# A change to a kernel

A Trainium2 kernel in raw Bass. Each change is traced through the code before it is run; then its result is given, and at the end why.

## The inputs

From the reference program:

~~~python
kernel_name = 'mk_gnn_resnorm_d4_gnn_r32_0ce99b'
~~~

The reference program's inputs, by name, type and shape:

~~~text
x: float32 [3125, 128]
src: int32 [50000]
dst: int32 [50000]
edge_attr_128: float32 [50000, 128]
edge_attr_4: float32 [50000, 4]
edge_attr_8: float32 [50000, 8]
edge_type_32: int32 [50000]
node_type_16: int32 [3125]
L0_gnn_Wk: float32 [2, 16, 128, 128]
L0_gnn_Wq: float32 [2, 16, 128, 128]
L0_gnn_Wv: float32 [2, 16, 128, 128]
L0_gnn_Wa: float32 [2, 16, 128, 128]
L0_gnn_Watt: float32 [2, 8, 32, 16, 16]
L0_gnn_Wmsg: float32 [2, 8, 32, 16, 16]
L0_gnn_pri: float32 [2, 8, 32]
L0_gnn_skip: float32 [2, 16]
L0_gnn_ln_g: float32 [2, 128]
L0_gnn_ln_b: float32 [2, 128]
L0_gnn_ff_w: float32 [128, 128]
L0_gnn_ff_b: float32 [128]
L1_gnn_We: float32 [128, 128]
L1_gnn_be: float32 [128]
L1_gnn_W1: float32 [256, 128]
L1_gnn_b1: float32 [128]
L1_gnn_W2: float32 [128, 128]
L1_gnn_b2: float32 [128]
L2_gnn_W_up_s: float32 [32, 32]
L2_gnn_W_up_v: float32 [32, 32]
L2_gnn_A1: float32 [8, 64]
L2_gnn_b1: float32 [64]
L2_gnn_A2: float32 [64, 64]
L2_gnn_b2: float32 [64]
L2_gnn_A3: float32 [64, 128]
L2_gnn_W_out_s: float32 [64, 32]
L2_gnn_W_out_v: float32 [64, 32]
L3_gnn_W1: float32 [128, 128]
L3_gnn_b1: float32 [128]
L3_gnn_g1: float32 [128]
L3_gnn_bt1: float32 [128]
L3_gnn_W2: float32 [128, 128]
L3_gnn_b2: float32 [128]
L3_gnn_g2: float32 [128]
L3_gnn_bt2: float32 [128]
~~~

## The kernel

This version passes the check below. Parts that the changes do not touch are left out, as marked.

~~~python
# ... lines 1 to 7 stand in the diff
P = 128
N, E = 3125, 50000
NT = -(-N // P)
NP = NT * P
W = 512
# ... lines 13 to 16 left out
NC = NP // CH
TILES = EP // P
STREAMS, BLOCK, SEEK = 56, 8, 8
TURNS, BLOCKS = TILES // STREAMS, STREAMS // BLOCK
EARLY_TURNS = 13
SEEKS = (range(13, 30), range(30, TILES // SEEK))
COUNTS = {"qkv0": range(0, 24), "tab0": range(24, 152), "att0": range(152, 176), "upd0": range(176, 196),
          "qkv1": range(196, 220), "tab1": range(220, 348), "att1": range(348, 372), "upd1": range(372, TILES)}
EXT = N + 1
# ... lines 26 to 31 stand in the diff
PIECES = 16
FIRST_WIPES = 12
EARLY_WIPES = 21
# ... lines 35 to 38 left out
CHUNK = 4
# ... lines 40 to 45 left out
    def sb(self, name, shape, dt=F32):
        return self.stack.enter_context(self.nc.sbuf_tensor(f"{self.tag}_{name}", shape, dt))
    def ps(self, name, shape=(P, W)):
        return self.stack.enter_context(self.nc.psum_tensor(f"{self.tag}_{name}", list(shape), F32))
    def sem(self, name):
        s = self.nc.alloc_semaphore(f"{self.tag}_{name}")
        self.sems.append(s)
        return s
# ... lines 54 to 77 left out
def at(q, k, d):
    return q + (k + d) // 4, (k + d) % 4
def linked(eng, sem):
    return linked_from(eng, sem, 0)
def linked_from(eng, sem, begins):
    done = [begins]
    def link(ins):
        done[0] += 1
        ins.then_inc(sem, 1)
        eng.wait_ge(sem, done[0])
    return link
def constants(nc, K):
    with Stage(nc, "cst") as s:
# ... lines 91 to 93 left out
        head, tile, part = s.sb("head", [P, P], I32), s.sb("tile", [P, HS], I32), s.sb("part", [P, 1], I32)
        headf, tilef = s.sb("headf", [P, P]), s.sb("tilef", [P, HS])
        low, high = s.sb("low", [P, 1], I32), s.sb("high", [P, 1], I32)
# ... lines 97 to 99 left out
        def _(pool):
# ... lines 101 to 115 left out
            link(nc.gpsimd.iota(part[:, :], pattern=[[0, 1]], base=0, channel_multiplier=1))
# ... lines 117 to 120 left out
        def _(dve):
            dve.wait_ge(made, 15)
            done = [15]
            def link(ins):
# ... lines 125 to 130 stand in the diff
            link(nc.vector.tensor_scalar(high[:, :], part[:, :], 3, None, ALU.arith_shift_right))
            link(nc.vector.tensor_copy(lowf[:, :], low[:, :]))
            link(nc.vector.tensor_copy(highf[:, :], high[:, :]))
# ... lines 134 to 137 left out
def prepare(nc, K, D, hx, w):
    C = EP // P
    with Stage(nc, "idx") as s:
        searchable, typed, loaded, tiles_in, fetched, wiper, formed, opened, made = (
            s.sem(x) for x in ("searchable", "typed", "loaded", "tiles_in", "fetched", "wiper", "formed", "opened", "made"))
        marked, ranked, counted, celled, degreed, sought = (
            s.sem(x) for x in ("marked", "ranked", "counted", "celled", "degreed", "sought"))
# ... lines 145 to 147 left out
        based, placed_rows, kinded, alphaed, gated, numbered, blank, sent, filled, rows_in = (
            s.sem(x) for x in ("based", "placed_rows", "kinded", "alphaed", "gated", "numbered", "blank", "sent", "filled", "rows_in"))
# ... lines 150 to 153 left out
        bias = s.sb("bias", [P, C], BF16)
# ... lines 155 to 184 left out
        bank, shift, place, base, kind, alpha = (s.ps(x) for x in ("bank", "shift", "place", "base", "kind", "alpha"))
        S = search_space(s)
# ... lines 187 to 190 left out
        def _(sp):
            sp.wait_ge(wiper, 1)
            for i in range(2):
                part = slice(i * SLOTS // 2, (i + 1) * SLOTS // 2)
                sp.dma_start(slots_d[:, part, :], K.zero[:, 0:SLOTS // 2 * ROW].rearrange("p (t d) -> p t d", d=ROW)).then_inc(blank, 16)
# ... lines 196 to 200 left out
        def _(act):
# ... lines 202 to 218 left out
            act.dma_start(D.start_bias.rearrange("(p c) -> p c", p=P), bias[:, :]).then_inc(marks_out, 16)
# ... lines 220 to 223 left out
            nc.scalar.activation(K.rank_own[:, :, :].rearrange("p j g -> p (j g)"), bank[:, 0:TILES], ACT.Copy).then_inc(kept, 1)
# ... lines 225 to 227 left out
            for l in range(LAYERS):
                nc.scalar.activation(gates[:, l, :], gate[:, l:l + 1].broadcast_to([NTYPES, P]), ACT.Copy).then_inc(gated, 1)
            load_projection(nc, K, D, act, 0, w)
            act.wait_ge(degreed, 1)
            with nc.allow_non_contiguous_dma(reason="one number of each node"):
                act.dma_start(D.degree.rearrange("(t p) -> p t", p=P), K.degree[:, :]).then_inc(stored, 16)
# ... lines 234 to 238 left out
        def _(pool):
            nc.gpsimd.iota(node_i[:, :], pattern=[[P, NT]], base=0, channel_multiplier=1).then_inc(fetched, 1)
            nc.gpsimd.memset(K.zero[:, :], 0.0).then_inc(wiper, 1)
            nc.gpsimd.iota(ids[:, :], pattern=[[1, SLOTS]], base=0, channel_multiplier=0).then_inc(numbered, 1)
# ... lines 243 to 267 left out
        def _(pe):
# ... lines 269 to 286 left out
            pe.wait_ge(counted, 1)
# ... lines 288 to 293 left out
        def _(dve):
# ... lines 295 to 328 left out
            dve.wait_ge(numbered, 2)
# ... lines 330 to 364 left out
            dve.sem_inc(counted, 1)
# ... lines 366 to 384 left out
            for i in range(EARLY_TURNS):
                search(nc, K, dve, S, i, i)
            dve.wait_ge(filled, 16)
# ... lines 388 to 399 stand in the diff
        sp.dma_start(rows[:, i * WIPE:(i + 1) * WIPE], K.zero[:, 0:WIPE]).then_inc(K.cleared, 16)
def load_chunks(nc, K, D, sp):
    short, whole = (G - (CHUNKS - 1) * CHUNK) * J * HEADS, (CHUNKS - 1) * CHUNK * W
# ... lines 403 to 407 left out
def search_space(s):
    S = Names()
    S.sought, S.weighed, S.counted, S.placed = (s.sem(x) for x in ("s_sought", "s_weighed", "s_counted", "s_placed"))
    S.seek = [s.ps(f"seek{u}") for u in range(2)]
    S.equal = [s.sb(f"equal{u}", [P, P]) for u in range(2)]
    S.found, S.again, S.away = (s.sb(x, [P, SEEK]) for x in ("found", "again", "away"))
    return S
def lay_cells(nc, K, pe, S, i, turn):
    half = SEEK // 2
    for h in range(2):
        if i >= 1:
            pe.wait_ge(S.weighed, (2 * (i - 1) + h + 1) * half)
        for j in range(half):
            col = turn * SEEK + h * half + j
            last = nc.tensor.transpose(S.seek[h][:, j * P:(j + 1) * P], K.cell[:, col:col + 1].broadcast_to([P, P]), K.ident[:, :])
        last.then_inc(S.sought, 1)
def search(nc, K, dve, S, i, turn):
    half = SEEK // 2
    for k in range(SEEK):
        col = turn * SEEK + k
        if k % half == 0:
            dve.wait_ge(S.sought, 2 * i + k // half + 1)
        if k == 0 and i >= 1:
            dve.wait_ge(S.counted, 5 * i)
        if i * SEEK + k >= 2:
            dve.wait_ge(S.weighed, i * SEEK + k - 1)
        nc.vector.scalar_tensor_tensor(S.equal[k % 2][:, :], S.seek[k // half][:, k % half * P:(k % half + 1) * P],
                                       K.cell[:, col:col + 1], K.before[:, :], ALU.is_equal, ALU.mult,
# ... lines 436 to 442 stand in the diff
    nc.vector.tensor_tensor(S.away[:, :], K.spare[:, turn * SEEK % STREAMS:turn * SEEK % STREAMS + SEEK], K.cell[:, part], ALU.subtract).then_inc(S.counted, 1)
    dve.wait_ge(S.counted, 5 * i + 3)
    nc.vector.tensor_tensor(S.away[:, :], S.away[:, :], S.again[:, :], ALU.mult).then_inc(S.counted, 1)
    dve.wait_ge(S.counted, 5 * i + 4)
    nc.vector.tensor_tensor(S.away[:, :], S.away[:, :], K.cell[:, part], ALU.add).then_inc(S.counted, 1)
    dve.wait_ge(S.counted, 5 * i + 5)
    nc.vector.tensor_copy(K.place[:, part], S.away[:, :]).then_inc(S.placed, 1)
# ... lines 450 to 455 left out
def project(nc, K, D, l, hx, w, wk, wv, rows, outs, seeks, turns):
    M = 3 * P
    n, tiles, RO = SLOTS // J, -(-NT // J), 4
    with Stage(nc, f"qkv{l}") as s:
# ... lines 460 to 466 left out
        acc = [s.ps(f"acc{j}") for j in range(J)]
# ... lines 468 to 470 left out
        S = search_space(s)
# ... lines 472 to 492 left out
        def _(pool):
            nc.gpsimd.memset(wk[:, :, :], 0.0).then_inc(w_zeroed, 1)
            nc.gpsimd.memset(wv[:, :, :], 0.0).then_inc(w_zeroed, 1)
            if l == 0:
                pool.wait_ge(K.wiped, 16 * (3 * NT - 1))
# ... lines 498 to 540 left out
        def _(act):
            def turn_out(k):
# ... lines 543 to 545 left out
                nc.scalar.activation(turn[k % 2][:, :], flip[k % 2][:, :], ACT.Copy).then_inc(copied, 1)
# ... lines 547 to 572 left out
def update(nc, K, D, l, hx, store, next_w, turns):
# ... lines 574 to 576 left out
    with Stage(nc, f"upd{l}") as s:
# ... lines 578 to 580 left out
        less, mixed, counted, summed, rooted, over, shifted, normed, graded, stored = (
# ... lines 582 to 595 left out
        acc = [s.ps(f"acc{u}") for u in range(2)]
        STACK, R, FEATS = P // 16, 2, 4
# ... lines 598 to 614 left out
        def part(k):
# ... lines 616 to 701 left out
        def _(act):
# ... lines 703 to 727 left out
            def root(r):
                act.wait_ge(summed, HALF * (r + 1))
                nc.scalar.activation(sd[:, half(r)], mv[:, half(r), 1:2].rearrange("p j o -> p (j o)"), ACT.Sqrt,
                                     bias=K.eps[:, 0:1]).then_inc(rooted, 1)
# ... lines 732 to 824 left out
def first_rows(nc, K, D, tag, x, out):
    with Stage(nc, tag) as s:
# ... lines 827 to 830 left out
        h_turned, h_copied, mapped, added, counted, summed, rooted, over, normed = (
# ... lines 832 to 845 left out
        acc, res = ([s.ps(f"{x}{u}") for u in range(2)] for x in ("acc", "res"))
# ... lines 847 to 874 left out
        def _(pe):
# ... lines 876 to 896 left out
            def join(k):
# ... lines 898 to 910 left out
                for j in range(m):
                    at = slice(j * P, (j + 1) * P)
# ... lines 913 to 927 left out
        def _(act):
# ... lines 929 to 938 left out
            for k in range(n):
# ... lines 940 to 953 left out
                nc.scalar.activation(sd[u][:, 0:m], mv[u][:, 0:m, 1:2].rearrange("p j o -> p (j o)"), ACT.Sqrt,
                                     bias=K.eps[:, 0:1]).then_inc(rooted, 1)
# ... lines 956 to 1011 left out
def next_rows(nc, K, D, tag, x, cols=None, weight=None, through=None, rows=None, scale=None, dram=None, final=None):
    with Stage(nc, tag) as s:
        n = -(-NT // J)
        sums_in = [s.sem(f"sums_in{k}") for k in range(n)]
        loaded, mapped, split, held, added, counted, summed, rooted, over, normed = (
# ... lines 1017 to 1029 left out
        acc, res = ([s.ps(f"{x}{u}") for u in range(2)] for x in ("acc", "res"))
# ... lines 1031 to 1103 left out
        def _(act):
            def copy_x(k):
# ... lines 1106 to 1109 left out
                nc.scalar.activation(x_turn[u][:, 0:size], x_flip[u][:, 0:size], ACT.Copy).then_inc(x_copied, 1)
            for k in range(n + 1):
                if k >= 1 and through is not None:
                    copy_x(k - 1)
                if k < n:
# ... lines 1115 to 1118 left out
                    nc.scalar.activation(sd[u][:, 0:m], mv[u][:, 0:m, 1:2].rearrange("p j o -> p (j o)"), ACT.Sqrt,
                                         bias=K.eps[:, 0:1]).then_inc(rooted, 1)
# ... lines 1121 to 1126 left out
        def _(dve):
# ... lines 1128 to 1148 left out
            for k in range(n):
# ... lines 1150 to 1164 left out
                last.then_inc(counted, 1)
                dve.wait_ge(counted, k + 1)
# ... lines 1167 to 1174 left out
                nc.vector.reciprocal(rs[u][:, 0:m], sd[u][:, 0:m]).then_inc(over, 1)
# ... lines 1176 to 1178 left out
                if k >= 1 and through is not None:
                    keep(k - 1)
            if through is not None:
                keep(n - 1)
def adjacency(nc, K, D, tag, rows, out, spare, low_part, relu_bias=None, prepare=None, residual=None, residual_bias=None):
    R = 4
    with Stage(nc, tag) as s:
# ... lines 1186 to 1192 stand in the diff
        span_high, span_low, marks = s.sb("span_high", [STREAMS, P], F32R), s.sb("span_low", [STREAMS, P], F32R), s.sb("marks", [STREAMS, N + N % 2], F32R)
        topped, halved, spanned = s.sem("topped"), s.sem("halved"), s.sem("spanned")
        col = s.sb("col", [P, 1])
        n = -(-N // W)
        acc = [s.ps(f"acc{c}") for c in range(n)]
        ext = s.ps("ext")
        zeroed, weights_in, made = s.sem("zeroed"), s.sem("weights_in"), s.sem("made")
        up, *down = prepare or (None,)
        tmp = [s.sb(f"tmp{i}", [P, 32]) for i in range(2)]
        bias_in, biased, root_made, scale_made, scale_out = (
            s.sem(x) for x in ("bias_in", "biased", "root_made", "scale_made", "scale_out"))
        next_bias = s.sb("next_bias", [P, P])
        root = s.sb("root", [P, NT])
        out_scale = 1.0 / (10.0 * (2 * 32) ** 0.5)
        matrix = D.matrix[0:NP * AW, :].rearrange("(t p c) o -> t p (c o)", p=P, c=AW)
        block = s.block()
        def part(c):
            return slice(c * W, min(N, c * W + W))
# ... lines 1211 to 1224 stand in the diff
                if i == R - 1 and residual is not None:
                    sp.dma_start(next_bias[:, :], residual_bias.partition_broadcast(P)).then_inc(bias_in, 16)
                if i == R and prepare is not None:
                    sp.wait_ge(scale_made, 1)
                    with nc.allow_non_contiguous_dma(reason="one number of each node"):
                        sp.dma_start(D.scale.rearrange("(t p) -> p t", p=P), K.isd_rows[:, :]).then_inc(scale_out, 16)
                if i == R - 1 and prepare is not None:
# ... lines 1232 to 1240 left out
            if prepare is not None:
                sp.wait_ge(scale_out, 16)
        @block.gpsimd
        def _(pool):
            nc.gpsimd.iota(ids, pattern=[[1, N + N % 2]], base=0, channel_multiplier=0).then_inc(numbered, 1)
            nc.gpsimd.memset(out[:, N:NP], 0.0).then_inc(padded, 1)
            pool.wait_ge(padded, 1)
            if prepare is not None:
                for m in (up, *down, *tmp):
                    nc.gpsimd.memset(m[:, :], 0.0).then_inc(zeroed, 1)
        @block.tensor
# ... lines 1252 to 1264 stand in the diff
                    last.then_inc(ended, 1)
                for own in (high, low):
                    for c in range(n):
                        if i == NT - 1 and own is low and c == 0:
                            pe.wait_ge(taken, 1)
                            nc.tensor.transpose(ext[0:STREAMS, P:2 * P], ends[:, :], K.ident[:, :]).then_inc(tipped, 1)
                        last = add(i, c, own)
                last.then_inc(used, 1)
            pe.wait_ge(copied, 1)
            pe.wait_ge(hot, 1)
            for c in range(n):
                m = even(c).stop - even(c).start
                nc.tensor.matmul(acc[c][:, 0:m], span_high[:, :], marks[:, even(c)], start=False, stop=False)
# ... lines 1278 to 1295 stand in the diff
                link(nc.vector.tensor_scalar(down[0][0:32, 0:32], tmp[0][0:32, :], out_scale, None, ALU.mult))
                for i in range(3):
                    blk = slice(32 + 32 * i, 64 + 32 * i)
# ... lines 1299 to 1304 stand in the diff
            nc.vector.tensor_copy(span_high[:, :], ext[0:STREAMS, P:2 * P]).then_inc(spanned, 1)
            dve.wait_ge(spanned, 1)
            nc.vector.tensor_tensor(span_low[:, :], ext[0:STREAMS, P:2 * P], span_high[:, :].bitcast(F32), ALU.subtract).then_inc(copied, 1)
            if relu_bias is None:
                for c in range(n):
                    dve.wait_ge(summed, c + 1)
                    nc.vector.tensor_tensor(out[:, part(c)], acc[c][:, 0:part(c).stop - part(c).start], K.isd[:, part(c)],
                                            ALU.mult).then_inc(done, 1)
# ... lines 1313 to 1322 stand in the diff
                    nc.scalar.activation(out[:, part(c)], acc[c][:, 0:part(c).stop - part(c).start], ACT.Relu,
                                         bias=col[:, 0:1]).then_inc(done, 1)
def count_tiles(nc, K, D, pool, tiles, added):
    for n, col in enumerate(tiles):
# ... lines 1327 to 1329 left out
        nc.gpsimd.indirect_dma_start(D.matrix, bass.IndirectOffsetOnAxis(ap=K.place[:, col:col + 1], axis=0),
                                     K.count[:, col:col + 1], None, compute_op=ALU.add).then_inc(added[b % BLOCKS], 16)
# ... lines 1332 to 1334 left out
def relation_table(nc, K, D, tag, wk, wv, key, value, query, turns, mark_chunks):
    Q = 4
    with Stage(nc, tag) as s:
# ... lines 1338 to 1341 left out
        part = [s.sb(f"part{q}", [P, RELS // Q, 2 * P]) for q in range(Q)]
# ... lines 1343 to 1368 left out
        def _(sp):
            sp.dma_start(D.query_nodes.rearrange("(t p) d -> p t d", p=P), query[:, :, 0:P]).then_inc(query_out, 16)
            def tile(t):
                for q in range(Q):
                    sp.wait_ge(evac_low, t * 8 + 2 * q + 2)
                    sp.wait_ge(evac_high, t * 8 + 2 * q + 2)
                    sp.dma_start(table[bass.ds(t, 1), :, q * 8:q * 8 + 8, :].rearrange("t p r d -> (t p) r d"),
                                 part[q][:, :, :]).then_inc(stored[q], 16)
# ... lines 1377 to 1403 left out
        def _(act):
            def load(t, u):
                if not (isinstance(t, int) and t < 2):
                    act.wait_ge(product, (t - 1) * 16)
                nc.scalar.activation(kv[u][:, 0, :], key[:, bass.ds(t * P, P)], ACT.Copy).then_inc(node_in, 1)
                nc.scalar.activation(kv[u][:, 1, :], value[:, bass.ds(t * P, P)], ACT.Copy).then_inc(node_in, 1)
            def tile(t, u):
                for c in range(8):
# ... lines 1412 to 1416 left out
                    nc.scalar.activation(quad_columns(c // 2, 2 + c % 2),
                                         bank[c // 2 % 2 * 4 + 2 + c % 2][:, :].rearrange("p (n r d) -> p n r d", n=2, d=QUAD),
                                         ACT.Copy).then_inc(evac_high, 1)
# ... lines 1420 to 1436 left out
def attention(nc, K, D, tag, l, spare, turns):
# ... lines 1438 to 1440 left out
    with Stage(nc, tag) as s:
# ... lines 1442 to 1455 left out
        bias, same = K.chunk_bias, K.chunk_same
# ... lines 1457 to 1484 left out
        decay, share, own, past, peer, mine, less_own = (x[:, 0:TILES] for x in hall[3:10])
# ... lines 1486 to 1611 left out
        def _(act):
# ... lines 1613 to 1626 left out
            def weigh(h):
# ... lines 1628 to 1631 left out
                at = h % CHUNK * J * HEADS
# ... lines 1633 to 1685 left out
        def _(dve):
# ... lines 1687 to 1692 left out
            def score(g):
# ... lines 1694 to 1703 left out
                at = g % CHUNK * J * HEADS
                nc.vector.tensor_reduce(logit[c % 2][:, at:at + J * HEADS], prod[g % 2][:, :, :].rearrange("p j (n d) -> p (j n) d", d=HS),
                                        AX.X, ALU.add).then_inc(reduced, 1)
            def find_top(c):
                n, u = width(c), c % 2
                at = slice(c * P, (c + 1) * P)
# ... lines 1710 to 1713 left out
                nc.vector.tensor_tensor_scan(rise[0:n, :], bias[0:n, at], pt[u][0:n, 0:P], -BIG, ALU.add, ALU.max).then_inc(rising, 1)
# ... lines 1715 to 1717 left out
                nc.vector.tensor_tensor_scan(top[u][0:n, ::-1], bias[0:n, after][:, ::-1], rise[0:n, ::-1], -BIG, ALU.add, ALU.max).then_inc(topped, 1)
# ... lines 1719 to 1722 left out
            def count_up(c):
                n, u = width(c), c % 2
                at = slice(c * P, (c + 1) * P)
# ... lines 1726 to 1729 left out
                nc.vector.tensor_tensor_scan(tally[u][0:n, 1, :], same[0:n, at], weight[u][0:n, :], 0.0, ALU.mult, ALU.add).then_inc(tallied, 1)
# ... lines 1731 to 1739 left out
            def share_out(h):
# ... lines 1741 to 1744 left out
                at = h % CHUNK * J * HEADS
# ... lines 1746 to 1791 left out
            for i, (here, run) in enumerate(((first_sum, run_sum), (first_den, run_den))):
                nc.vector.tensor_tensor(here, here, own, ALU.mult).then_inc(opened, 1)
# ... lines 1794 to 1807 left out
def graph_layers(nc, K, D, tag, x, first, sums, normal, low_part, diagonal):
    R = 4
    with Stage(nc, tag) as s:
        cells_in = [s.sem(f"cells_in{r}") for r in range(R)]
        used, ended, taken, tipped, copied, summed, evened, counted, pooled, rooted, coined = (
# ... lines 1813 to 1819 stand in the diff
        lows = [low_part[:, :].rearrange("p (t d) -> p t d", d=P), s.sb("low1", [P, NT, P], F32R)]
        span_high, span_low, marks = s.sb("span_high", [STREAMS, P], F32R), s.sb("span_low", [STREAMS, P], F32R), s.sb("marks", [STREAMS, N + N % 2], F32R)
        topped, halved, spanned = s.sem("topped"), s.sem("halved"), s.sem("spanned")
        ends = s.sb("ends", [P, STREAMS])
        n, steps = -(-N // W), -(-NT // J)
# ... lines 1825 to 1830 left out
        acc = [s.ps(f"acc{c}") for c in range(n)]
        ext = s.ps("ext")
        matrix = D.matrix[0:NP * AW, :].rearrange("(t p c) o -> t p (c o)", p=P, c=AW)
        block = s.block()
        def part(c):
            return slice(c * W, min(N, c * W + W))
        def whole(c):
# ... lines 1838 to 1844 stand in the diff
            return acc[n - 2 + k % 2]
        @block.sync
        def _(sp):
            for l in range(2):
                for i, v in enumerate(D.l3[l][1:]):
                    sp.dma_start(cols[:, l, i:i + 1], v.rearrange("(p o) -> p o", o=1)).then_inc(cols_in, 16)
# ... lines 1851 to 1857 stand in the diff
                        sp.dma_start(next_shift[:, :], D.l3[1][3].partition_broadcast(P)).then_inc(shift_in, 16)
        @block.gpsimd
        def _(pool):
            nc.gpsimd.iota(ids, pattern=[[1, N + N % 2]], base=0, channel_multiplier=0).then_inc(numbered, 1)
            nc.gpsimd.memset(sums[:, N:NP], 0.0).then_inc(padded, 1)
            pool.wait_ge(padded, 1)
        @block.tensor
        def _(pe):
            def add(l, i, own, c):
                m = even(c).stop - even(c).start
                if l and i == 0 and own is highs[l]:
# ... lines 1869 to 1884 stand in the diff
                        last.then_inc(ended, 1)
                    for own in (highs[l], lows[l]):
                        for c in range(n):
                            if i == NT - 1 and own is lows[l] and c == 0:
                                pe.wait_ge(taken, l + 1)
                                nc.tensor.transpose(ext[0:STREAMS, P:2 * P], ends[:, :], K.ident[:, :]).then_inc(tipped, 1)
                            last = add(l, i, own, c)
                    last.then_inc(used, 1)
                pe.wait_ge(copied, l + 1)
                pe.wait_ge(hot, 1)
                for c in range(n):
                    m = even(c).stop - even(c).start
                    nc.tensor.matmul(acc[c][:, 0:m], span_high[:, :], marks[:, even(c)], start=False, stop=False)
                    nc.tensor.matmul(acc[c][:, 0:m], span_low[:, :], marks[:, even(c)], start=False, stop=True).then_inc(summed, 1)
                if l == 0:
                    pe.wait_ge(weight_in, 16)
                    pe.wait_ge(evened, n)
                    for k in range(steps):
# ... lines 1903 to 1907 left out
                                                    weight[:, :], start=True, stop=True)
                        last.then_inc(mapped, 1)
        @block.scalar
# ... lines 1911 to 1918 stand in the diff
                act.wait_ge(padded, 1)
                for c in range(n):
                    if l == 0:
                        nc.scalar.activation(normal[:, whole(c)], sums[:, whole(c)], ACT.Relu,
                                             scale=gain[:, 0:1], bias=off[:, 0:1]).then_inc(lit, 1)
                        if c >= 2:
                            act.wait_ge(kept, c - 1)
                            nc.scalar.activation(highs[1][:, tiles(c - 2), :], second[:, tiles(c - 2), :], ACT.Copy).then_inc(topped, 1)
                    elif c % 2 == 0:
                        nc.scalar.activation(normal[:, whole(c)], sums[:, whole(c)], ACT.Identity, bias=off[:, 1:2]).then_inc(lit, 1)
                if l == 0:
                    for k in range(steps - 2, steps):
                        act.wait_ge(kept, k + 1)
# ... lines 1932 to 1949 stand in the diff
                nc.vector.tensor_copy(span_high[:, :], ext[0:STREAMS, P:2 * P]).then_inc(spanned, 1)
                dve.wait_ge(spanned, l + 1)
                nc.vector.tensor_tensor(span_low[:, :], ext[0:STREAMS, P:2 * P], span_high[:, :].bitcast(F32), ALU.subtract).then_inc(copied, 1)
                for c in range(n):
                    m = part(c).stop - part(c).start
                    dve.wait_ge(summed, l * n + c + 1)
                    nc.vector.tensor_tensor(sums[:, part(c)], acc[c][:, 0:m], K.isd[:, part(c)], ALU.mult).then_inc(evened, 1)
                    if c >= 1:
                        dve.wait_ge(evened, l * n + c)
                        nc.vector.bn_stats(stat[:, l, c - 1, :], sums[:, part(c - 1)]).then_inc(counted, 1)
                dve.wait_ge(evened, l * n + n)
                nc.vector.bn_stats(stat[:, l, n - 1, :], sums[:, part(n - 1)]).then_inc(counted, 1)
# ... lines 1962 to 1967 stand in the diff
                dve.wait_ge(rooted, l + 1)
                link(nc.vector.reciprocal(rs[:, l:l + 1], sd[:, l:l + 1]))
                link(nc.vector.tensor_tensor(gain[:, l:l + 1], rs[:, l:l + 1], scale, ALU.mult))
                if l == 0:
                    link(nc.vector.scalar_tensor_tensor(off[:, 0:1], off[:, 0:1], gain[:, 0:1], shift, ALU.mult, ALU.add))
                    for k in range(steps):
                        dve.wait_ge(mapped, k + 1)
                        m = tiles(k).stop - tiles(k).start
                        nc.vector.tensor_tensor(second[:, tiles(k), :], bank(k)[:, 0:m * P].rearrange("p (t d) -> p t d", d=P),
                                                K.isd_rows[:, tiles(k)].unsqueeze(2).broadcast_to([P, m, P]), ALU.mult).then_inc(kept, 1)
                        if k >= 1:
                            halve(1, k - 1, second)
                    halve(1, steps - 1, second)
# ... lines 1981 to 1984 left out
def messages(nc, K, D, tag, down):
    RR, RS, RO = 8, 8, 6
    with Stage(nc, tag) as s:
# ... lines 1988 to 2083 left out
        def _(act):
# ... lines 2085 to 2091 left out
            def copy_up(g):
                for n in range(2):
# ... lines 2094 to 2096 left out
                    nc.scalar.activation(un[g % 2][n][:, :], pu[n][:, :], ACT.Copy).then_inc(upcopied, 1)
            def copy_out(g):
# ... lines 2099 to 2102 left out
                nc.scalar.activation(out[k][:, :, :].rearrange("p j d -> p (j d)"), pback[:, :], ACT.Copy).then_inc(copied, 1)
# ... lines 2104 to 2169 left out
def build(nc, D, out):
    def dram(name, shape, dt=F32):
        return nc.dram_tensor(name, shape, dt).ap()
    D.same = dram("same", (EP,), U8)
    D.start_bias = dram("start_bias", (EP,), BF16)
    D.rank = dram("rank", (EP,), U8)
    D.query_nodes = dram("query_nodes", (NP, P))
# ... lines 2177 to 2183 stand in the diff
    D.rows = dram("rows", (NP, P))
    D.slots = dram("slots", (SLOTS * P, ROW))
    D.qkv = dram("qkv", (SLOTS * P, 3 * P))
    D.h_slots = dram("h_slots", (SLOTS * P, P))
    D.hidden = dram("hidden", (P, EP // 2))
    K = Names()
    with ExitStack() as stack:
        def sb(name, shape, dt=F32, st=stack):
            return st.enter_context(nc.sbuf_tensor(name, shape, dt))
        K.ident, K.mean, K.spread = (sb(x, [P, P]) for x in ("ident", "meanm", "spread"))
        K.mask16 = sb("mask16", [P, HS])
        K.eps, K.ones, K.pid = sb("eps", [P, 1]), sb("ones", [P, 1]), sb("pid", [P, 1])
        K.end, K.start = sb("end", [P, NT], I32), sb("start", [P, NT], I32)
# ... lines 2197 to 2203 stand in the diff
        wide = sb("a", [P, NP])
        a = wide[:, 0:NP]
        with ExitStack() as inner:
            hx = sb("hx", [P, SLOTS, ROW], st=inner)
            K.end_slot = sb("end_slot", [P, SLOTS], I32, st=inner)
            K.kvrow, K.first_node, K.first_end = sb("kvrow", [P, TILES], I32, st=inner), sb("first_node", [G, J], I32, st=inner), sb("first_end", [G, J], I32, st=inner)
            K.rank_own, K.link, K.cont = sb("rank_own", [P, J, G], st=inner), sb("link", [P, TILES], st=inner), sb("cont", [P, TILES], st=inner)
            K.chunk_bias, K.chunk_same = (sb(x, [P, CHUNKS * P + 1], BF16, st=inner) for x in ("chunk_bias", "chunk_same"))
            K.kinds, K.alpha = sb("kinds", [P, SLOTS // J], I32, st=inner), sb("alpha", [P, LAYERS, SLOTS], st=inner)
            K.cleared, K.wiped, K.chunked = (nc.alloc_semaphore(x) for x in ("cleared", "wiped", "chunked"))
            K.zero = wide
# ... lines 2215 to 2230 left out
            nc.clear_and_free_semaphores([K.cleared, K.wiped, K.chunked])
# ... lines 2232 to 2245 left out
        K.isd, diagonal = sb("isd", [P, NP]), sb("diagonal", [P, P])
# ... lines 2247 to 2286 left out
    D = Names()
    for name, a in arrays.items():
        ap = nc.dram_tensor(f"in_{name}", a.shape, mybir.dt.from_np(a.dtype), kind="ExternalInput").ap()
        D.__dict__[name] = ap
    D.l3 = [(D.L3_gnn_W1, D.L3_gnn_b1, D.L3_gnn_g1, D.L3_gnn_bt1), (D.L3_gnn_W2, D.L3_gnn_b2, D.L3_gnn_g2, D.L3_gnn_bt2)]
# ... lines 2292 to 2295 left out
~~~

## The check

Each version is built for the chip and then run in the instruction-level simulator with its race detector on. The run must end, and the outputs must be finite and agree with the reference within bounds. A version can fail by a data race, a semaphore race, a deadlock, NaN or inf, wrong values, a read of memory that it has not written, or a refusal by the build. The simulator fills memory that was never written with NaN and refuses most reads of bytes that still belong to an earlier tile.

## Change 1, to the kernel above

~~~diff
--- before.py
+++ after.py
@@ -1,7 +1,8 @@
 from contextlib import ExitStack
 import concourse.bass as bass
 import concourse.mybir as mybir
-F32, I32, BF16, U8, F32R = mybir.dt.float32, mybir.dt.int32, mybir.dt.bfloat16, mybir.dt.uint8, mybir.dt.float32r
+F32, I32, BF16, F16, U8, F32R = (
+    mybir.dt.float32, mybir.dt.int32, mybir.dt.bfloat16, mybir.dt.float16, mybir.dt.uint8, mybir.dt.float32r)
 ALU = mybir.AluOpType
 ACT = mybir.ActivationFunctionType
 AX = mybir.AxisListType
@@ -26,6 +27,7 @@
 AW = -(-(EXT + STREAMS) // 32) * 32
 NTYPES, RELS, HEADS, HS, LAYERS = 16, 32, 8, 16, 2
 SLOTS = 40
+CUT = 1536
 BIG = 1.0e30
 FAR = 1.0e6
 QUAD = 2 * HS
@@ -125,6 +127,7 @@
                 done[0] += 1
                 ins.then_inc(made, 1)
                 dve.wait_ge(made, done[0])
+            link(nc.vector.tensor_copy(K.ident16[:, :], K.ident[:, :]))
             link(nc.vector.tensor_copy(K.pid[:, :], pid[:, :]))
             link(nc.vector.tensor_copy(K.spare[:, :], spare[:, :]))
             link(nc.vector.tensor_scalar(low[:, :], part[:, :], HEADS - 1, None, ALU.bitwise_and))
@@ -388,12 +391,13 @@
             link(nc.vector.tensor_copy(K.end_slot[:, :], hx[:, :, P:P + 1].rearrange("p t o -> p (t o)")))
 def wipe_matrix(nc, K, D, sp, rows):
     cells = D.matrix[0:NP * AW, :].rearrange("(k p c) o -> k p (c o)", p=P, c=AW)
+    blank = K.zero[:, :].bitcast(F16)
     for i in rows:
         own = slice(i * P, min(N, i * P + P))
         if i:
-            sp.dma_start(cells[i][:, 0:own.start], K.zero[:, 0:own.start]).then_inc(K.wiped, 16)
-        sp.dma_start(cells[i][:, own], K.ident[:, 0:own.stop - own.start]).then_inc(K.wiped, 16)
-        sp.dma_start(cells[i][:, own.stop:AW], K.zero[:, own.stop:AW]).then_inc(K.wiped, 16)
+            sp.dma_start(cells[i][:, 0:own.start], blank[:, 0:own.start]).then_inc(K.wiped, 16)
+        sp.dma_start(cells[i][:, own], K.ident16[:, 0:own.stop - own.start]).then_inc(K.wiped, 16)
+        sp.dma_start(cells[i][:, own.stop:AW], blank[:, own.stop:AW]).then_inc(K.wiped, 16)
 def clear_queries(nc, K, D, sp, pieces):
     rows = D.query_rows.rearrange("(p c) d -> p (c d)", p=P)
     for i in pieces:
@@ -436,7 +440,7 @@
                                        accum_out=S.found[:, k:k + 1]).then_inc(S.weighed, 1)
     part = slice(turn * SEEK, (turn + 1) * SEEK)
     dve.wait_ge(S.weighed, (i + 1) * SEEK)
-    nc.vector.tensor_copy(K.count[:, part], S.found[:, :]).then_inc(S.counted, 1)
+    nc.vector.tensor_scalar(K.count[:, part], S.found[:, :], 256.0, None, ALU.min).then_inc(S.counted, 1)
     nc.vector.tensor_scalar(S.again[:, :], S.found[:, :], 256.0, None, ALU.is_ge).then_inc(S.counted, 1)
     if i >= 1:
         dve.wait_ge(S.placed, i)
@@ -1186,7 +1190,9 @@
         cells_in = [s.sem(f"cells_in{r}") for r in range(R)]
         used, ended, taken, tipped, copied, summed, numbered, hot, loaded, done, padded = (
             s.sem(x) for x in ("used", "ended", "taken", "tipped", "copied", "summed", "numbered", "hot", "loaded", "done", "padded"))
-        cells = [s.sb(f"cells{r}", [P, AW]) for r in range(R)]
+        cells = [s.sb(f"cells{r}", [P, AW], F16) for r in range(R)]
+        counts = [s.sb(f"counts{r}", [P, AW], F32R) for r in range(2)]
+        left, right = s.sem("left"), s.sem("right")
         ids = spare[0:STREAMS, 0:N + N % 2].bitcast(I32)
         ends = s.sb("ends", [P, STREAMS])
         high, low = s.sb("high", [P, NT, P], F32R), low_part[:, :].rearrange("p (t d) -> p t d", d=P)
@@ -1211,14 +1217,24 @@
         def tiles(k):
             return slice(k * J, min(NT, k * J + J))
         steps = -(-NT // J)
-        counts = [cell[:, :].bitcast(F32R) for cell in cells]
+        def widen_left(dve, t):
+            if t >= 2:
+                dve.wait_ge(used, t - 1)
+            dve.wait_ge(cells_in[t % R], 16 * (t // R + 1))
+            nc.vector.tensor_copy(counts[t % 2][:, 0:CUT], cells[t % R][:, 0:CUT]).then_inc(left, 1)
+        def widen_right(act, t):
+            if t >= 2:
+                act.wait_ge(used, t - 1)
+            act.wait_ge(cells_in[t % R], 16 * (t // R + 1))
+            nc.scalar.activation(counts[t % 2][:, CUT:AW], cells[t % R][:, CUT:AW], ACT.Copy).then_inc(right, 1)
         def even(c):
             return slice(c * W, min(N + N % 2, c * W + W))
         @block.sync
         def _(sp):
             for i in range(NT):
                 if i >= R:
-                    sp.wait_ge(used, i - R + 1)
+                    sp.wait_ge(left, i - R + 1)
+                    sp.wait_ge(right, i - R + 1)
                 sp.dma_start(cells[i % R][:, :], matrix[i]).then_inc(cells_in[i % R], 16)
                 if i == 0 and relu_bias is not None:
                     sp.dma_start(col[:, :], relu_bias.rearrange("(p o) -> p o", o=1)).then_inc(loaded, 16)
@@ -1252,13 +1268,14 @@
         def _(pe):
             def add(i, c, own):
                 m = even(c).stop - even(c).start
-                return nc.tensor.matmul(acc[c][:, 0:m], own[:, i, :], counts[i % R][:, even(c)],
+                return nc.tensor.matmul(acc[c][:, 0:m], own[:, i, :], counts[i % 2][:, even(c)],
                                         start=i == 0 and own is high, stop=False)
             def add_ends(i):
-                nc.tensor.matmul(ext[:, 0:STREAMS], high[:, i, :], counts[i % R][:, EXT:EXT + STREAMS], start=i == 0, stop=False)
-                return nc.tensor.matmul(ext[:, 0:STREAMS], low[:, i, :], counts[i % R][:, EXT:EXT + STREAMS], start=False, stop=i == NT - 1)
+                nc.tensor.matmul(ext[:, 0:STREAMS], high[:, i, :], counts[i % 2][:, EXT:EXT + STREAMS], start=i == 0, stop=False)
+                return nc.tensor.matmul(ext[:, 0:STREAMS], low[:, i, :], counts[i % 2][:, EXT:EXT + STREAMS], start=False, stop=i == NT - 1)
             for i in range(NT):
-                pe.wait_ge(cells_in[i % R], 16 * (i // R + 1))
+                pe.wait_ge(left, i + 1)
+                pe.wait_ge(right, i + 1)
                 pe.wait_ge(halved, i // J + 1)
                 last = add_ends(i)
                 if i == NT - 1:
@@ -1278,18 +1295,24 @@
                 nc.tensor.matmul(acc[c][:, 0:m], span_low[:, :], marks[:, even(c)], start=False, stop=True).then_inc(summed, 1)
         @block.vector
         def _(dve):
-            dve.wait_ge(numbered, 1)
             for k in range(steps):
                 dve.wait_ge(topped, k + 1)
                 nc.vector.tensor_tensor(low[:, tiles(k), :], rows[:, tiles(k), :], high[:, tiles(k), :].bitcast(F32), ALU.subtract).then_inc(halved, 1)
+                widen_left(dve, k)
+                if k == 0 and prepare is not None:
+                    dve.wait_ge(root_made, 1)
+                    nc.vector.reciprocal(K.isd_rows[:, :], root[:, :]).then_inc(scale_made, 1)
+            dve.wait_ge(numbered, 1)
             nc.vector.tensor_scalar(marks[:, :], ids, K.last[:, 0:1], None, ALU.is_equal).then_inc(hot, 1)
+            for i in range(steps, 10):
+                widen_left(dve, i)
             if residual is not None:
                 dve.wait_ge(bias_in, 16)
                 nc.vector.tensor_tensor(residual[:, :, :], residual[:, :, :], next_bias[:, :].unsqueeze(1).broadcast_to([P, NT, P]),
                                         ALU.add).then_inc(biased, 1)
+            for i in range(10, 16):
+                widen_left(dve, i)
             if prepare is not None:
-                dve.wait_ge(root_made, 1)
-                nc.vector.reciprocal(K.isd_rows[:, :], root[:, :]).then_inc(scale_made, 1)
                 dve.wait_ge(weights_in, 16 * 12)
                 link = linked(dve, made)
                 link(nc.vector.tensor_scalar(up[:, :], up[:, :], 32 ** -0.5, None, ALU.mult))
@@ -1299,6 +1322,8 @@
                     link(nc.vector.tensor_scalar(down[0][blk, blk], tmp[0][blk, :], out_scale, None, ALU.mult))
                     link(nc.vector.tensor_scalar(down[1][0:32, blk], tmp[1][0:32, :], out_scale, None, ALU.mult))
                     link(nc.vector.tensor_scalar(down[1][blk, 0:32], tmp[1][blk, :], out_scale * 3 ** -0.5, None, ALU.mult))
+            for i in range(16, NT):
+                widen_left(dve, i)
             dve.wait_ge(ended, 1)
             nc.vector.tensor_copy(ends[:, :], ext[:, 0:STREAMS]).then_inc(taken, 1)
             dve.wait_ge(tipped, 1)
@@ -1313,10 +1338,13 @@
         if relu_bias is not None:
             @block.scalar
             def _(act):
+                if prepare is not None:
+                    nc.scalar.activation(root[:, :], K.degree[:, :], ACT.Sqrt, bias=K.ones[:, 0:1]).then_inc(root_made, 1)
                 for k in range(steps):
                     nc.scalar.activation(high[:, tiles(k), :], rows[:, tiles(k), :], ACT.Copy).then_inc(topped, 1)
-                if prepare is not None:
-                    nc.scalar.activation(root[:, :], K.degree[:, :], ACT.Sqrt, bias=K.ones[:, 0:1]).then_inc(root_made, 1)
+                    widen_right(act, k)
+                for i in range(steps, NT):
+                    widen_right(act, i)
                 act.wait_ge(loaded, 16)
                 for c in range(n):
                     act.wait_ge(summed, c + 1)
@@ -1813,7 +1841,9 @@
             s.sem(x) for x in ("used", "ended", "taken", "tipped", "copied", "summed", "evened", "counted", "pooled", "rooted", "coined"))
         numbered, hot, padded, cols_in, weight_in, shift_in, biased, warmed, lit, mapped, kept, moved = (
             s.sem(x) for x in ("numbered", "hot", "padded", "cols_in", "weight_in", "shift_in", "biased", "warmed", "lit", "mapped", "kept", "moved"))
-        cells = [s.sb(f"cells{r}", [P, AW]) for r in range(R)]
+        cells = [s.sb(f"cells{r}", [P, AW], F16) for r in range(R)]
+        counts = [s.sb(f"counts{r}", [P, AW], F32R) for r in range(2)]
+        left, right = s.sem("left"), s.sem("right")
         second = s.sb("second", [P, NT, P])
         ids = normal[0:STREAMS, 0:N + N % 2].bitcast(I32)
         highs = [s.sb(f"high{l}", [P, NT, P], F32R) for l in range(2)]
@@ -1838,7 +1868,16 @@
             return slice(c * W, min(NP, c * W + W))
         def tiles(k):
             return slice(k * J, min(NT, k * J + J))
-        counts = [cell[:, :].bitcast(F32R) for cell in cells]
+        def widen_left(dve, t):
+            if t >= 2:
+                dve.wait_ge(used, t - 1)
+            dve.wait_ge(cells_in[t % R], 16 * (t // R + 1))
+            nc.vector.tensor_copy(counts[t % 2][:, 0:CUT], cells[t % R][:, 0:CUT]).then_inc(left, 1)
+        def widen_right(act, t):
+            if t >= 2:
+                act.wait_ge(used, t - 1)
+            act.wait_ge(cells_in[t % R], 16 * (t // R + 1))
+            nc.scalar.activation(counts[t % 2][:, CUT:AW], cells[t % R][:, CUT:AW], ACT.Copy).then_inc(right, 1)
         def even(c):
             return slice(c * W, min(N + N % 2, c * W + W))
         def bank(k):
@@ -1851,7 +1890,8 @@
                 for i in range(NT):
                     t = l * NT + i
                     if t >= R:
-                        sp.wait_ge(used, t - R + 1)
+                        sp.wait_ge(left, t - R + 1)
+                        sp.wait_ge(right, t - R + 1)
                     sp.dma_start(cells[t % R][:, :], matrix[i]).then_inc(cells_in[t % R], 16)
                     if l == 0 and i == R - 1:
                         sp.dma_start(weight[:, :], D.l3[1][0]).then_inc(weight_in, 16)
@@ -1869,16 +1909,17 @@
                     pe.wait_ge(evened, c + 1)
                     if c >= n - 2:
                         pe.wait_ge(kept, steps)
-                return nc.tensor.matmul(acc[c][:, 0:m], own[:, i, :], counts[(l * NT + i) % R][:, even(c)],
+                return nc.tensor.matmul(acc[c][:, 0:m], own[:, i, :], counts[(l * NT + i) % 2][:, even(c)],
                                         start=i == 0 and own is highs[l], stop=False)
             def add_ends(l, i):
-                at = counts[(l * NT + i) % R][:, EXT:EXT + STREAMS]
+                at = counts[(l * NT + i) % 2][:, EXT:EXT + STREAMS]
                 nc.tensor.matmul(ext[:, 0:STREAMS], highs[l][:, i, :], at, start=i == 0, stop=False)
                 return nc.tensor.matmul(ext[:, 0:STREAMS], lows[l][:, i, :], at, start=False, stop=i == NT - 1)
             for l in range(2):
                 for i in range(NT):
                     t = l * NT + i
-                    pe.wait_ge(cells_in[t % R], 16 * (t // R + 1))
+                    pe.wait_ge(left, t + 1)
+                    pe.wait_ge(right, t + 1)
                     pe.wait_ge(halved, l * steps + i // J + 1)
                     last = add_ends(l, i)
                     if i == NT - 1:
@@ -1911,8 +1952,16 @@
         def _(act):
             for k in range(steps):
                 nc.scalar.activation(highs[0][:, tiles(k), :], first[:, tiles(k), :], ACT.Copy).then_inc(topped, 1)
+                widen_right(act, k)
             nc.scalar.activation(warm[:, :], K.ones[:, :], ACT.Sqrt).then_inc(warmed, 1)
+            for t in range(steps, NT + 1):
+                widen_right(act, t)
             for l in range(2):
+                if l == 0:
+                    widen_right(act, NT + 1)
+                else:
+                    for t in range(NT + 2, 2 * NT):
+                        widen_right(act, t)
                 act.wait_ge(pooled, l + 1)
                 nc.scalar.activation(sd[:, l:l + 1], mv[:, l, 1:2], ACT.Sqrt, bias=K.eps[:, 0:1]).then_inc(rooted, 1)
                 act.wait_ge(coined, 5 if l == 0 else 7)
@@ -1932,18 +1981,26 @@
                         nc.scalar.activation(highs[1][:, tiles(k), :], second[:, tiles(k), :], ACT.Copy).then_inc(topped, 1)
         @block.vector
         def _(dve):
-            dve.wait_ge(numbered, 1)
             def halve(l, k, rows):
                 dve.wait_ge(topped, l * steps + k + 1)
                 nc.vector.tensor_tensor(lows[l][:, tiles(k), :], rows[:, tiles(k), :], highs[l][:, tiles(k), :].bitcast(F32), ALU.subtract).then_inc(halved, 1)
             for k in range(steps):
                 halve(0, k, first)
+                widen_left(dve, k)
+            dve.wait_ge(numbered, 1)
             nc.vector.tensor_scalar(marks[:, :], ids, K.last[:, 0:1], None, ALU.is_equal).then_inc(hot, 1)
+            for t in range(steps, 10):
+                widen_left(dve, t)
             dve.wait_ge(shift_in, 16)
             nc.vector.tensor_tensor(x[:, :, :], x[:, :, :], next_shift[:, :].unsqueeze(1).broadcast_to([P, NT, P]), ALU.add).then_inc(biased, 1)
             dve.wait_ge(cols_in, 48 * 2)
             link = linked(dve, coined)
+            for t in range(10, NT + 1):
+                widen_left(dve, t)
             for l in range(2):
+                if l:
+                    for t in range(NT + 2, 2 * NT):
+                        widen_left(dve, t)
                 dve.wait_ge(ended, l + 1)
                 nc.vector.tensor_copy(ends[:, :], ext[:, 0:STREAMS]).then_inc(taken, 1)
                 dve.wait_ge(tipped, l + 1)
@@ -1962,6 +2019,8 @@
                 dve.wait_ge(counted, (l + 1) * n)
                 nc.vector.bn_aggr(mv[:, l, :], stat[:, l, :, :].rearrange("p c s -> p (c s)")).then_inc(pooled, 1)
                 dve.wait_ge(pooled, l + 1)
+                if l == 0:
+                    widen_left(dve, NT + 1)
                 bias, scale, shift = (cols[:, l, i:i + 1] for i in range(3))
                 link(nc.vector.tensor_tensor(mean[:, l:l + 1], mv[:, l, 0:1], bias, ALU.add))
                 link(nc.vector.tensor_tensor(off[:, l:l + 1], bias, mean[:, l:l + 1], ALU.subtract))
@@ -2177,7 +2236,7 @@
     D.degree = dram("degree", (NP,))
     D.scale = dram("scale", (NP,))
     D.query_rows = dram("query_rows", (EP, P))
-    D.matrix = dram("matrix", (NP * AW + (STREAMS + SEEK) * P, 1))
+    D.matrix = dram("matrix", (NP * AW + (STREAMS + SEEK) * P, 1), F16)
     D.table = dram("table", (NP * RELS, 2 * P))
     D.att_sums = dram("att_sums", (EP, P + HEADS))
     D.sums = dram("sums", (EP, P))
@@ -2197,7 +2256,8 @@
         K.degree, K.has = sb("degree_sb", [P, NT]), sb("has", [P, NT])
         K.all_ones = sb("all_ones", [P, P])
         K.before, K.upto, K.spare = sb("before", [P, P]), sb("upto", [P, P]), sb("spare", [P, STREAMS + SEEK])
-        K.cell, K.count, K.place = sb("cell", [P, TILES]), sb("count", [P, TILES]), sb("place", [P, TILES], I32)
+        K.cell, K.count, K.place = sb("cell", [P, TILES]), sb("count", [P, TILES], F16), sb("place", [P, TILES], I32)
+        K.ident16 = sb("ident16", [P, P], F16)
         K.last = sb("last", [STREAMS, 1])
         K.isd_rows, K.slot = sb("isd_rows", [P, NT]), sb("slot", [P, NT], I32)
         constants(nc, K)
~~~

### Trace

1. The hunks in order, facts only.
 - Imports gain `F16`; `CUT = 1536` is new.
 - `constants`: a linked copy `K.ident` → `K.ident16`, one more `made` increment.
 - `wipe_matrix`: source becomes `K.zero` bitcast to F16 and `K.ident16`.
 - `search`: `K.count` is written through `min 256`, still one `S.counted` increment.
 - `adjacency` buffers: four F16 `cells`, two F32R `counts`, semaphores `left`, `right`.
 - `adjacency` queues: SP waits on `left`/`right`, PE waits on them and reads `counts[i % 2]`; DVE and ACT gain widening copies; the reciprocal, the `numbered` wait and the `root` activation move.
 - `graph_layers`: the same over 2·NT tiles.
 - `D.matrix` and `K.count` become F16; `K.ident16` is allocated.

2. Sizes. N=3125, so NT=25 and NP=3200. EXT=3126; 3126+56=3182 rounds to AW=3200. Old cells took 4·12800=51200 bytes a partition. New: 4·6400+2·12800=51200. `ident16` adds 256, while `K.count` falls to half of TILES·4. TILES is about 392, so 784 bytes go. Space does not grow.

3. `ident16`. Does the copy read `K.ident` before it exists? `dve.wait_ge(made, 15)` precedes it, and `link` then counts 16, 17 and so on, waiting each time. The pool lines that make `K.ident` are left out, so which of the 15 it is cannot be read; the DVE lines left out after the copy are four. The added link shifts later waits through `done[0]` consistently.

4. Wiping. The bitcast of `K.zero` [128,3200] F32 gives 6400 F16 columns; zero bits stay zero. `sp.wait_ge(wiper, 1)` stands ahead on the printed SP queue of `prepare`. Block 0 writes 0:128 and 128:3200. Block 12 writes 0:1536, 1536:1664, 1664:3200. Block 24 writes 0:3072, 3072:3125, 3125:3200. All columns are covered. Source and destination are both F16, so no cast is asked of the SP queue; the Trainium skill's DMA page allows casts only from GpSimd. The count is 2+24·3=74, matching `16 * (3 * NT - 1)`.

5. Counting. Is F16 exact here? Integers to 2048 are. A column's found value of 256 or more sends that entry to a spare cell through `again`/`away`, and the clamp keeps the discarded value at 256. With about 7 turns per stream at most 1792 is added to a spare cell. The `again` test still reads `S.found` rather than the clamped count. The five `S.counted` increments per turn are unchanged. Source `K.count[:, col:col+1]` and `D.matrix` share F16 in the accumulating GpSimd DMA, the engine that the DMA page requires for accumulation. Whether the builder objects to F16 addition there, the Trainium skill does not say. Cell indices reach 10.24M, unaffected by the dtype.

6. New operands. `tensor_copy` F16 → F32R and `activation` Copy F16 → F32R are SBUF to SBUF. DVE covers 0:1536, ACT 1536:3200, disjoint; both PE reads (`even(c)` up to 3126 and 3126:3182) lie inside the union.

7. `adjacency`, slots. Can a widen overwrite counts in use? Tile t waits `used` ≥ t−1, that is tile t−2 complete. Tile 2 waits 1, tile 12 waits 11, tile 24 waits 23. `used` hangs on a tile's last matmul, and the tensor page states that matmuls complete in program order, so the `add_ends` reads are also over. Can SP overwrite cells in use? Tile 4 waits `left` ≥ 1 and `right` ≥ 1, so both readers of slot 0 are done; tile 24 waits 21. Each `cells_in[r]` therefore has one DMA in flight: no intermediate count can meet 16·k.

8. `adjacency`, progress. J is in a left-out line; `tiles` and 512-column banks suggest 4, steps=7. The ranges 0..6, 7..9, 10..15, 16..24 then cover every tile once. PE tile 0 needs left 1, right 1, halved 1, all at k=0. At k=6 DVE waits `topped` 7 and `used` ≥ 5; tile 4 needs halved 2. ACT k=6 has the same `used` wait after issuing its `topped`. No cycle.

9. The moved reciprocal. SP at i=4 stops on `scale_made`. Had DVE placed it after tile 9, would SP starve it of cells? It now runs after `widen_left(0)`, whose cells come from i=0; `root` is ACT's first instruction. `weights_in` and `bias_in` waits fall after tiles 15 and 9, with their loads issued at i=3. The `weights_in` loads themselves are left out. The circle stays open.

10. The moved `numbered` wait. Subtractions and widens do not touch `ids`; `marks` still follows the wait. Its increment `hot` comes before the late `ended` wait, and PE needs it only after all tiles.

11. `adjacency`, end. Tile 24's `low` PE matmuls wait for `taken`, which DVE gives after `widen_left(24)`. That widen needs only tile 22. ACT's block exists only with `relu_bias`; `topped` was already there, so a call without it would already have stopped at `topped`.

12. `graph_layers`, layer switch. DVE widens 0..25 before `ended` 1; tile 25 waits `used` 24, tile 23 complete. ACT widens 0..25, then 26, waiting `used` 25. Tile 24 depends on DVE's `taken`, not on ACT, so ACT gets through to `pooled`. DVE widens 26 after `pooled`, long after tile 24. Then `coined` goes to 5 unchanged, and ACT proceeds.

13. Layer 1. PE tile 25 needs left 26, right 26, halved 8, and `evened`/`kept`; DVE's layer-0 tail has no `used` wait, so it finishes `kept` and `halve`. Tile 26 needs 27, already given. Tile 27 is widened at l=1 by both engines, waiting `used` 26, tile 25. Tile 49 waits 48. SP t=30 waits left 27; t=49 waits 46. The counts total 50 on each semaphore. `ids` in `normal` is consumed by `marks` before `pooled`, hence before ACT writes `normal`.

14. Forecast. The riskiest printed access is the two-slot `counts` rewrite, closed by `wait_ge(used, t - 1)`; the layer switch is closed by putting tile 26 ahead of ACT's and after DVE's `pooled`. What remains open is the builder's view of F16 accumulation and the left-out constant lines. A pass is expected.

Verdict before the run: it passes the check (chance of passing: 84 in 100).

### Result

The version deadlocked.

~~~text
DeadlockException: Deadlock detected!
simulate(): machine quiescent with 5 timeline(s) still parked — deadlock:
  Core 0: DVE waits for SP, SP waits for DVE.
  The program has branches, so an instruction said to be still to come may never run.
  Core 0: DVE is stuck at I-37740 (EventSemaphore, just before kernel.py:1875): gcn_cols_in (Sem118) is 48 and must be >= 96. SP I-36380 (DMACopy, kernel.py:1889) would add 16, but comes 22 instructions after I-36348, where SP is stuck; 2 more instructions would add to it.
  Core 0: SP is stuck at I-36348 (EventSemaphore, just before kernel.py:1895): gcn_left (Sem127) is 10 and must be >= 11. DVE I-37741 (TensorCopy, kernel.py:1875) would add 1, but comes 1 instruction after I-37740, where DVE is stuck; 39 more instructions would add to it.
  Core 0: PE is stuck at I-36657 (EventSemaphore, just before kernel.py:1916): gcn_left (Sem127) is 10 and must be >= 11. DVE I-37741 (TensorCopy, kernel.py:1875) would add 1, but comes 1 instruction after I-37740, where DVE is stuck; 39 more instructions would add to it.
  Core 0: ACT is stuck at I-37544 (EventSemaphore, just before kernel.py:1880): gcn_used (Sem104) is 10 and must be >= 11. PE I-36673 (Matmult, kernel.py:1912) would add 1, but comes 16 instructions after I-36657, where PE is stuck; 39 more instructions would add to it.
  ... the rest is left out
~~~

## Trying a fix

The message closes a ring in `graph_layers`. DVE has 48 of the 96 it wants on `cols_in`. SP issues three column loads, 48, before layer 0's tiles and the other three only after tile 24. SP is at tile 14, waiting `left` >= 14-4+1 = 11, but `left` is 10: tiles 0 to 9 are widened and tile 10 stands behind DVE's wait. PE at tile 10 wants `left` 11, and ACT at tile 12 wants `used` 11. The change set this off by making SP depend on DVE's `left` and placing `range(10, NT + 1)` after the unchanged wait. A repair can let the widening run first and still guard `cols`. Moving the wait below that loop does both and leaves SP's order alone. The printed `shift_in`, `bias_in` and `scale_made` waits show no such ring.

~~~diff
--- before.py
+++ after.py
@@ -1994,8 +1994,8 @@
             dve.wait_ge(shift_in, 16)
             nc.vector.tensor_tensor(x[:, :, :], x[:, :, :], next_shift[:, :].unsqueeze(1).broadcast_to([P, NT, P]), ALU.add).then_inc(biased, 1)
-            dve.wait_ge(cols_in, 48 * 2)
             link = linked(dve, coined)
             for t in range(10, NT + 1):
                 widen_left(dve, t)
+            dve.wait_ge(cols_in, 48 * 2)
             for l in range(2):
                 if l:
~~~

SP reaches the second three column loads once `left` and `right` are 21, which DVE now gives before its wait. `cols` is first read on DVE's printed queue after `pooled`, so the wait still guards it. Tile 25's widen needs `used` 24, not `taken`, so no new ring appears there. No count or space changes. The remaining risk is a fault later in the layer switch or in numerics, which the deadlock hid. Chance of passing: 86 in 100.

The patched version passed the check.

The run confirms that moving the wait ends the ring and that later waits and values hold in the check; the patched version was not run on a chip. It cures the fault: `cols` stays guarded and no part of the change is given up. The forecast says of `left` and `right` at 21, "which DVE now gives before its wait"; DVE raises only `left`, and ACT raises `right`. No other printed place needs mending.

## Why change 1 failed

Each queue runs its own instructions in order, so an increment that stands behind a wait cannot help to satisfy that wait. The rule follows from the code and the message; the Trainium skill's page on hangs lists unsatisfiable semaphore waits as a cause, and a chip would hang too (not run).

Before the change SP waited on `used`, which PE raised from `cells_in` and `halved`. DVE's halving stood ahead of the `cols_in` wait, so the loads of both layers' columns never depended on what followed it.

The trace in hindsight. Step 12 went wrong: "DVE widens 0..25 before `ended` 1". It treated the widens as one run and passed over `dve.wait_ge(cols_in, 48 * 2)`, which the diff prints between `range(steps, 10)` and `range(10, NT + 1)`. No step asked when SP issues those loads, although `for i, v in enumerate(D.l3[l][1:])` is printed inside `for l in range(2):`.

Step 9 made this test for `scale_made`, `bias_in` and `weights_in` in `adjacency`; the twin waits in `graph_layers` went without it. Step 13 checked SP at t = 30 and 49, which the failing run never reaches. Its phrase that the layer-0 tail "has no `used` wait" is also false: `widen_left(dve, NT + 1)` waits for `used` 25, harmlessly, since layer 0's tiles have ended by then. Step 12's "not on ACT" is false as worded too: PE's tile 24 waits for `right` 25, which ACT raises, but ACT raises it ahead of its own tile 26, so no cycle comes of it.

To carry over. When a load queue's slot wait moves to a semaphore raised by another engine, list every wait that stands ahead of any of that engine's increments, the first one included. For each, find where the load queue issues the awaited loads, counting those of a later outer-loop trip.
